# Windowed kNN graph convolution, then bidirectional row convolutional LSTM and normalisation

A Trainium2 kernel in raw Bass, and a series of changes to it. Each change is traced through the code, then its result is given.

The graph stage runs 32 groups of windows: the tensor engine forms similarity keys and edge products, the vector engine picks neighbours and takes maxima, the scalar engine applies Gelu, and Pool adds the residual; the scalar engine then writes the high part of the result into `xh`, and Pool the low part. A scan of 32 steps then runs in two directions `d`. In it PE sums `x_part` and `h_part` into `pz`, ACT takes the tanh values, DVE updates the cell and `h2`, and Pool writes `h2` back into `ht` for the next step. The sync queue loads weights and row copies, stores `h2` into `hist_d` and reloads it for the projection, whose output in `y_sb` is normalised and added to the residual. Every engine runs its own instruction stream, and only the named semaphores order one against another; SBUF bytes are reused through nested stacks of buffers.

## The inputs

The reference program's inputs, by name, type and shape:

~~~text
x: float32 [16, 48, 32, 32]
L0_conv_fc1_w: float32 [48, 48]
L0_conv_fc1_b: float32 [48]
L0_conv_fc1_s: float32 [48]
L0_conv_fc1_t: float32 [48]
L0_conv_ew: float32 [96, 96]
L0_conv_eb: float32 [96]
L0_conv_es: float32 [96]
L0_conv_et: float32 [96]
L0_conv_fc2_w: float32 [48, 96]
L0_conv_fc2_b: float32 [48]
L0_conv_fc2_s: float32 [48]
L0_conv_fc2_t: float32 [48]
L1_conv_w_f: float32 [192, 96, 3, 3]
L1_conv_b_f: float32 [192]
L1_conv_w_b: float32 [192, 96, 3, 3]
L1_conv_b_b: float32 [192]
L1_conv_w_proj: float32 [48, 96]
L1_conv_gamma: float32 [48]
L1_conv_beta: float32 [48]
~~~

## The kernel

This version passes the check below. Parts that the changes do not touch are left out, as marked.

~~~python
from contextlib import ExitStack
import concourse.bass as bass
from concourse import mybir
F32 = mybir.dt.float32
F32R = mybir.dt.float32r
U16 = mybir.dt.uint16
BF16 = mybir.dt.bfloat16
ALU = mybir.AluOpType
ACT = mybir.ActivationFunctionType
AX_X = mybir.AxisListType.X
P = 128
B, C, H, W = 16, 48, 32, 32
O = 2 * C
WS = 8
NODES = WS * WS
K = 9
KN = K - 1
PAIRS = B // 2
WROWS = H // WS
GROUPS = WROWS * PAIRS
WIN = 2 * (W // WS)
GN = WIN * NODES
HG = GN // 2
CHUNK = 512
CHUNKS = GROUPS * HG // CHUNK
HALF = 64
TOP = HALF + C
E9 = NODES * K
E8 = NODES * KN
Q = WIN // 2
SLOT = (W + 1) * B + 2
TAPS = 3
BX = B // 2
NX = BX * W
EPS = 1e-5
LOWEST = -3.0e38
def split(t):
    return t.rearrange("p (h n) -> p h n", h=2)
def build(nc, xs, xrow, w1, ones_sel, col1, jcol, wedge, edge_scale, edge_shift, ident9, w2, col2,
          wl, wp, gb, comb, out):
    y_d = nc.dram_tensor("y_d", [2, 2, C, GROUPS * HG], F32, kind="Internal").ap()
    xn_d = nc.dram_tensor("xn_d", [2, C + 1, GROUPS * HG], F32, kind="Internal").ap()
    idx_d = nc.dram_tensor("idx_d", [GROUPS, WIN, NODES, KN], U16, kind="Internal").ap()
    x1_d = nc.dram_tensor("x1_d", [H, C, B, W], F32, kind="Internal").ap()
    hist_d = nc.dram_tensor("hist_d", [H, 2, C, B, W], F32, kind="Internal").ap()
    with ExitStack() as ctx:
        def sem(name):
            return ctx.enter_context(nc.semaphore(name))
        def sb_in(stack):
            return lambda name, shape, dt: stack.enter_context(nc.sbuf_tensor(name, shape, dt))
# ... lines 51 to 57 left out
        with ExitStack() as sx:
# ... lines 59 to 71 left out
            pick = a("pick", [HALF, CHUNKS, HALF], F32R)
        with ExitStack() as sx:
            a = sb_in(sx)
            wl_raw = a("wl_raw", [P, 3, 2, 2, TAPS, TOP], F32)
            wl_head = a("wl_head", [P, 2, 2, TAPS, TOP], F32R)
            wl_rest = a("wl_rest", [P, 2, 2, 2, TAPS, TOP], F32R)
        x1r = sb("x1r", [P, H // 2, B * W], F32)
        w_xh = sb("w_xh", [P, 2, 2, 2, TAPS, TOP], F32R)
        w_e = sb("w_e", [P, 2, 2, TAPS, TOP], F32R)
        ht = sb("ht", [P, 2, SLOT], F32R)
        he = sb("he", [P, 2, SLOT], F32R)
        c2 = sb("c2", [P, 2, B * W], F32)
        with ExitStack() as s01:
            a = sb_in(s01)
            jcol_sb = a("jcol_sb", [P, 1], F32)
# ... lines 87 to 90 left out
            t2 = a("t2", [P, 2], F32)
            with ExitStack() as s1:
                a = sb_in(s1)
                y_hl = a("y_hl", [P, 2, GN], F32R)
                ib = a("ib", [P, 2, Q, E8], U16)
                with ExitStack() as s1w:
                    before_onehot = sb_in(s1w)
                    id_raw = before_onehot("id_raw", [P, E9], F32)
# ... lines 99 to 117 left out
        with ExitStack() as s2:
            a = sb_in(s2)
            wp_sb = a("wp_sb", [O, HALF], F32)
            gb_sb = a("gb_sb", [P, 2], F32)
            comb_sb = a("comb_sb", [P, 2, P], F32)
            bst = a("bst", [P, H // 2, 6], F32)
            mv = a("mv", [P, 2], F32)
            st = a("st", [P, 8], F32)
            a("past_edge_weights", [P, 240], F32)
            tif = a("tif", [P, 2, B * W], F32)
            tgo = a("tgo", [P, 2, B * W], F32)
            cu = a("cu", [P, 2, B * W], F32)
            cv = a("cv", [P, 2, B * W], F32)
            tc = a("tc", [P, 2, B * W], F32)
            h2 = a("h2", [P, 2, B * W], F32)
            hp = a("hp", [O, 2, 2, B * W], F32)
            y_sb = a("y_sb", [P, H // 2, B * W], F32)
        pz = ctx.enter_context(nc.psum_tensor("pz", [P, 4, 512], F32))
        p_edge = ctx.enter_context(nc.psum_tensor("p_edge", [P, 2, 512], F32))
        p_keys = ctx.enter_context(nc.psum_tensor("p_keys", [P, 512], F32))
        p_out = ctx.enter_context(nc.psum_tensor("p_out", [P, 512], F32))
        p_fc1 = (pz[:, 0], pz[:, 1], pz[:, 2])
        p_nrm = (p_keys, p_out)
        def p_inv(c):
            if c < CHUNKS // 2:
                return p_keys[:, :] if c % 2 else pz[:, 3]
            return pz[:, c % 4]
        p_y = (p_edge[:, 0], p_edge[:, 1])
        p_comb = p_keys
        names = """consts0 sel_here consts1 x_in0 x_in1 x_in2 x_in3 x_in4 x_in5 t1_ready table_here fc1_done y_ready y_sq_ready nrm_done
            y_hi_ready y_split y_stored0 y_stored1 y_stored2 y_stored3 nrm_ready norm_parts nrows_ready unit_ready pick_set t2_ready inv_mm xn_done
            xn_stored0 xn_stored1 xn_stored2 xn_stored3 zeros_set pads_set own_loaded edge_parts edge_w masks_set
            y_loaded0 y_loaded1 x_loaded0 x_loaded1 xres_loaded0 xres_loaded1 keys_done
            topk_parts topk_done idx_stored0 idx_stored1 idx_here onehots edge_mm edge_rest ab_high ab_low
            self_mm self_gel z_done gelus maxed self_maxed fc2_done z2_ready x1_sum x1_hi x1_split
            x1_stored0 x1_stored1 sp_passed dve_passed
            wl_loaded wl_scaled wl_split wl_moved scan_init gates tanh_if tanh_go cells cell_parts tanh_c
            pool_passed x_twin00 x_twin01 x_twin10 x_twin11 x_third0 x_third1
            h2_ready h_edge h_top h_lo hist0 hist1 consts2 wp_ready hp_loaded0 hp_loaded1 y_mm y_kept y_stats
            fold comb_mm stat x1r_pads x1r_loaded relus summed outs""".split()
        S = {n: sem(n) for n in names}
        block = ctx.enter_context(nc.Block())
        def reg(v, lo, n):
            return slice(v + lo, v + lo + n) if isinstance(v, int) else bass.ds(v + lo, n)
        def later(v, n=1):
            return not isinstance(v, int) or v >= n
        def nth(j, b, k):
            return j * 2 + (b + k), (b + k) % 2, j + (b + k) // 2
        def exists(g):
            return not isinstance(g, int) or 0 <= g < GROUPS
        def turns(engine, turn):
            for b in range(2):
                turn(0, b)
            with engine.Fori(1, GROUPS // 2 - 3) as j:
                for b in range(2):
                    turn(j, b)
            for j in range(GROUPS // 2 - 3, GROUPS // 2):
                for b in range(2):
                    turn(j, b)
        def passed(engine, name):
            engine.sem_inc(S[name], 1)
        def one_row(t, i):
            return t[:, reg(i, 0, 1)].rearrange("p o n -> p (o n)")
        def slots(first, g):
            wr, p = g // PAIRS, g % PAIRS
            return xh[first:first + C, reg(wr * WS, 0, WS), 0:(W + 1) * B] \
                .rearrange("c r (h n) -> c h r n", h=2)[:, :, :, reg(p * (W + 1), 1, W)]
        def by_row(t):
            return t.rearrange("c (h r w) -> c h r w", h=2, w=W)
        def h_slots(t, first, d):
            return t[first:first + C, d, 1:1 + (W + 1) * B].rearrange("p (b w) -> p b w", w=W + 1)[:, :, 0:W]
        def row_of(s, d):
            return s if d == 0 else s * -1 + (H - 1)
        @block.sync
        def _(sp):
# ... lines 193 to 195 left out
            for s in range(2):
                sp.dma_start(id_raw[HALF * s:HALF * s + HALF], ident9).then_inc(S["own_loaded"], 16)
            for dst, src in ((we_raw, wedge), (we_add, edge_shift)):
                sp.dma_start(dst[0:C], src[0:C]).then_inc(S["consts1"], 16)
                sp.dma_start(dst[C:O + 1], src[HALF:TOP + 1]).then_inc(S["consts1"], 16)
            sp.dma_start(we_mul[:], edge_scale.rearrange("(o n) -> o n", o=1).to_broadcast([P, O])) \
                .then_inc(S["consts1"], 16)
# ... lines 203 to 205 left out
            def store_y(c):
                sp.wait_ge(S["y_split"], c + 1)
                for h in range(2):
                    sp.dma_start(y_d[h, :, :, c * CHUNK:c * CHUNK + CHUNK].rearrange("q c n -> c q n"),
                                 y3[HALF * h:HALF * h + C, c % 4].bitcast(F32)).then_inc(S[f"y_stored{c % 4}"], 16)
            def store_unit(q):
                sp.wait_ge(S["unit_ready"], q + 1)
                for h in range(2):
                    dst = xn_d[h, C:C + 1].rearrange("o (q c n) -> (o q) c n", q=2, n=CHUNK)[q]
                    sp.dma_start(dst, unit[h::2, q]).then_inc(S[f"xn_stored{3 * q}"], 16)
            def store_xn(c):
                sp.wait_ge(S["xn_done"], c + 1)
                for h in range(2):
                    sp.dma_start(xn_d[h, 0:C, c * CHUNK:c * CHUNK + CHUNK], x_in[HALF * h:HALF * h + C, c]) \
                        .then_inc(S[f"xn_stored{min(c, 2) if c < CHUNKS // 2 else 3}"], 16)
            def load_y(g, b, n):
                if later(g, 2):
                    sp.wait_ge(S["self_mm"], g - 1)
                sp.dma_start(split(y_hl[0:O, b].bitcast(F32)),
                             y_d[:, :, :, reg(g * HG, 0, HG)].rearrange("h q c n -> (q c) h n")) \
                    .then_inc(S[f"y_loaded{b}"], 16)
            def load_keys(g, b, n):
                if later(g, 2):
                    sp.wait_ge(S["keys_done"], g - 1)
                for dst, rows in ((kl, C), (kr, C + 1)):
                    sp.dma_start(split(dst[0:rows, b]),
                                 xn_d[:, 0:rows, reg(g * HG, 0, HG)].rearrange("h c n -> c h n")) \
                        .then_inc(S[f"x_loaded{b}"], 16)
            def load_xres(g, b, n):
                if later(g, 2):
                    sp.wait_ge(S["x1_sum"], g - 1)
                sp.dma_start(kr[HALF:TOP, b], xrow[:, reg(g, 0, 1)].rearrange("c o n -> c (o n)")) \
                    .then_inc(S[f"xres_loaded{b}"], 16)
            def store_idx(g, b, n):
                sp.wait_ge(S["topk_done"], g + 1)
                sp.dma_start(idx_d[reg(g, 0, 1)].rearrange("o (t s) n k -> (o s n) t k", s=2), idx[:, b]) \
                    .then_inc(S[f"idx_stored{b}"], 16)
            def spread_idx(g, b, n):
                sp.wait_ge(S[f"idx_stored{b}"], n * 16 + 16)
                if later(g, 2):
                    sp.wait_ge(S["onehots"], g * 2 - 2)
                for s in range(2):
                    sp.dma_start(ib[HALF * s:HALF * s + HALF, b],
                                 idx_d[reg(g, 0, 1)].rearrange("o (t s) n k -> s o t (n k)", s=2)[s]
                                 .to_broadcast([HALF, Q, E8])).then_inc(S["idx_here"], 16)
# ... lines 251 to 290 left out
            store_unit(1)
            store_idx(1, 1, 0)
            for b in range(4):
                sp.wait_ge(S[f"y_stored{b}"], 32 * (CHUNKS // 4))
            store_xn(8)
            store_xn(9)
            spread_idx(1, 1, 0)
            sp.wait_ge(S["xn_stored2"], 32 * (CHUNKS // 2 - 2))
            load_keys(4, 0, 2)
            for c in range(10, CHUNKS):
                store_xn(c)
            load_y(2, 0, 1)
            store_idx(2, 0, 1)
            spread_idx(2, 0, 1)
            def load_scan_weights():
                for k, first, src, n in ((0, 0, HALF, C), (0, C, HALF, 16), (0, HALF, HALF, C), (0, TOP, HALF + 16, 16),
                                         (1, 0, 0, C + 1), (1, C + 1, C, 1), (1, C + 2, C + 2, 14), (1, HALF, 0, C),
                                         (1, TOP, HALF + 32, 16), (2, 0, 0, HALF), (2, HALF, 0, HALF)):
                    sp.dma_start(wl_raw[first:first + n, k], wl[src:src + n]).then_inc(S["wl_loaded"], 16)
            def move_scan_weights():
                sp.wait_ge(S["wl_split"], 4)
                for k, first, n in ((0, C, HALF - C), (0, TOP, P - TOP), (1, C + 1, 1), (1, TOP, P - TOP)):
                    sp.dma_start(w_xh[first:first + n, k].bitcast(F32), wl_rest[first:first + n, k].bitcast(F32)) \
                        .then_inc(S["wl_moved"], 16)
            def load_twins(s, d, b):
                row = row_of(s, d)
                for first, src in ((C, HALF), (TOP, HALF + 16)):
                    sp.dma_start(xh[first:first + 16, reg(row, 0, 1), 0:SLOT - 1].bitcast(F32),
                                 xh[src:src + 16, reg(row, 0, 1), 0:SLOT - 1].bitcast(F32)) \
                        .then_inc(S[f"x_twin{d}{b}"], 16)
            def load_third(s, d):
                if later(s):
                    sp.wait_ge(S["gates"], s * 4 + (2 * d - 2))
                src = xh[HALF + 32:TOP, reg(row_of(s, d), 0, 1), 0:SLOT - 1].rearrange("p o n -> p (o n)")
                sp.dma_start(ht[TOP:P, d, 0:SLOT - 1].bitcast(F32), src.bitcast(F32)) \
                    .then_inc(S[f"x_third{d}"], 16)
            def turn(j, b):
                if isinstance(j, int) and nth(j, b, 0)[0] == GROUPS - 6:
                    load_scan_weights()
                if isinstance(j, int) and nth(j, b, 0)[0] == GROUPS - 2:
                    for s in range(2):
                        load_twins(s, 0, s)
# ... lines 333 to 352 left out
            def store_h(s, d):
                sp.wait_ge(S["h2_ready"], s * 2 + (d + 1))
                dst = hist_d[reg(row_of(s, d), 0, 1), d].rearrange("o c b w -> (o c) (b w)")
                sp.dma_start(dst, h2[0:C, d]).then_inc(S[f"hist{d}"], 16)
            def load_h(s, b):
                for d in range(2):
                    sp.wait_ge(S[f"hist{d}"], s * 16 + 16)
                    passed(sp, "sp_passed")
                if later(s, H // 2 + 2):
                    sp.wait_ge(S["y_mm"], s - (H // 2 + 1))
                for q, row in ((0, s), (1, s * -1 + (H - 1))):
                    sp.dma_start(hp[:, b, q], hist_d[reg(row, 0, 1)].rearrange("o d c b w -> (o d c) (b w)")) \
                        .then_inc(S[f"hp_loaded{b}"], 16)
            def step(s, b):
                for d in range(2):
                    if not isinstance(s, int) or s + 1 < H:
                        load_third(s + 1, d)
                    if isinstance(s, int) and s + 2 < H // 2:
                        load_twins(s + 2, d, b)
                    store_h(s, d)
                if later(s, H // 2 + 1):
                    load_h(s - 1, 1 - b)
            step(0, 0)
            with sp.Fori(0, H // 4 - 2) as j:
                for b in range(2):
                    s = j * 2 + (1 + b)
                    for d in range(2):
                        load_third(s + 1, d)
                        load_twins(s + 2, d, 1 - b)
                        store_h(s, d)
            for s in range(13, 18):
                step(s, s % 2)
            with sp.Fori(0, H // 4 - 4) as j:
                for b in range(2):
                    step(j * 2 + (18 + b), b)
            sp.wait_ge(S["x1r_pads"], 1)
            with sp.Fori(0, 2) as j:
                for b in range(2):
                    i = j * 8 + 4 * b
# ... lines 392 to 400 left out
            load_h(31, 1)
            with sp.Fori(0, H // 8) as j:
                sp.wait_ge(S["summed"], j * 4 + 4)
                for q in range(2):
# ... lines 405 to 408 left out
        def _(pe):
            pe.wait_ge(S["consts0"], 32)
            def norms(c):
                q, at = c // (CHUNKS // 2), c % (CHUNKS // 2)
                pe.wait_ge(S["y_sq_ready"], c + 1)
                pe.matmul(p_nrm[q][0:CHUNKS, :], sel_sb[:, c, CHUNKS * q:CHUNKS * q + CHUNKS], y_sq[:, c % 3],
                          start=(at == 0), stop=(at == CHUNKS // 2 - 1)).then_inc(S["nrm_done"], 1)
            def chunk(c):
                if c in (0, 1, 2, 4, 8, 12):
                    pe.wait_ge(S[f"x_in{(0, 1, 2, 4, 8, 12).index(c)}"], 16)
                if c >= 3:
                    pe.wait_ge(S["y_sq_ready"], c - 2)
                pe.matmul(p_fc1[c % 3], w1_sb[0:TOP, :], one_row(x_in, c)[0:TOP], start=True, stop=True) \
                    .then_inc(S["fc1_done"], 1)
            def inverse(c):
                q, at = c // (CHUNKS // 2), c % (CHUNKS // 2)
                if at == 0:
                    pe.wait_ge(S["pick_set"], 2)
                    pe.wait_ge(S["nrows_ready"], 2 * q + 2)
                if c in (1, 2):
                    pe.wait_ge(S["nrm_ready"], 1)
                if q == 0 and c >= 2:
                    pe.wait_ge(S["xn_done"], c - 1)
                if q == 1 and at >= 4:
                    pe.wait_ge(S["xn_done"], c - 3)
                pe.matmul(p_inv(c), pick[0:C, 2 * at:2 * at + 2].rearrange("p h n -> p (h n)"), inv_hl[0:C],
                          start=True, stop=True).then_inc(S["inv_mm"], 1)
            def keys(g, b, n):
# ... lines 437 to 459 left out
            def edges_rest(g, b, n):
                pe.wait_ge(S["ab_high"], g + 1)
                for k in range(2):
                    mm = pe.matmul(p_edge[:, k, 0:4 * O], minus[:],
                                   ab_hi[:, b, 2 * k:2 * k + 2].rearrange("p q a o -> p (q a o)"),
                                   start=False, stop=True, skip_group_check=True)
                mm.then_inc(S["edge_rest"], 1)
# ... lines 467 to 490 left out
            def fc2(g, b, n):
                pe.wait_ge(S["self_maxed"], g + 1)
                pe.wait_ge(S["self_gel"], GROUPS if isinstance(g, int) and g + 3 > GROUPS else g + 3)
                pe.matmul(p_out[HALF:TOP, :], w2_sb[:, :], hmax[:, b], start=True, stop=True) \
                    .then_inc(S["fc2_done"], 1)
            def turn(j, b):
                def on(k, stage):
                    if exists(nth(j, b, k)[0]):
                        stage(*nth(j, b, k))
# ... lines 500 to 538 left out
            fc2(GROUPS - 1, 1, GROUPS // 2 - 1)
            def x_part(s, d, b, n=None):
                if later(s):
                    pe.wait_ge(S["tanh_if"], s * 2 + (d - 1))
                if n is not None:
                    pe.wait_ge(S[f"x_twin{d}{b}"], n * 32 + 32)
                for m in range(2):
                    if m and later(s):
                        pe.wait_ge(S["tanh_go"], s * 2 + (d - 1))
                    for t in range(TAPS):
                        rhs = xh[:, reg(row_of(s, d), 0, 1), t:t + (W + 1) * B] \
                            .rearrange("p o (b w) -> p (o b) w", w=W + 1)[:, :, 0:W]
                        pe.matmul(pz[0:TOP, 2 * d + m, :], w_xh[:, 0, d, m, t], rhs, start=(t == 0), stop=False)
            def h_part(s, d):
                if later(s):
                    pe.wait_ge(S["h_top"], s * 2 + (d - 1))
                    pe.wait_ge(S["h_edge"], s * 2 + (d - 1))
                def moving(t, rows, k):
                    return t[rows, d, k:k + (W + 1) * B].rearrange("p (b w) -> p b w", w=W + 1)[:, :, 0:W]
                for t in range(TAPS):
                    for m, src in ((0, ht), (1, he)):
                        rows = slice(HALF * m, HALF * m + C)
                        pe.matmul(pz[0:TOP, 2 * d + m, :], w_e[rows, d, m, t], moving(src, rows, t),
                                  start=False, stop=False)
                if later(s):
                    pe.wait_ge(S["h_lo"], s * 2 + (d - 1))
                pe.wait_ge(S[f"x_third{d}"], s * 16 + 16)
                for m in range(2):
                    for t in range(TAPS):
                        mm = pe.matmul(pz[0:TOP, 2 * d + m, :], w_xh[:, 1, d, m, t], moving(ht, slice(0, P), t),
                                       start=False, stop=(t == TAPS - 1))
                    mm.then_inc(S["gates"], 1)
            def project(i, b, n):
                pe.wait_ge(S[f"hp_loaded{b}"], n * 32 + 32)
                if later(i, 2):
                    pe.wait_ge(S["y_kept"], i - 1)
                for q in range(2):
                    mm = pe.matmul(p_y[b][HALF * q:HALF * q + HALF, :], wp_sb[:, :], hp[:, b, q],
                                   start=True, stop=True)
                mm.then_inc(S["y_mm"], 1)
            def step(s, b, n=None):
                h_part(s, 0)
                x_part(s, 1, b, n)
                h_part(s, 1)
                if s + 1 < H:
                    x_part(s + 1, 0, 1 - b)
                if later(s, H // 2 + 2):
                    project(s - (H // 2 + 2), b, (s - (H // 2 + 2)) // 2)
            pe.wait_ge(S["gelus"], 4 * GROUPS)
            pe.wait_ge(S["wl_split"], 4)
            pe.wait_ge(S["wl_moved"], 64)
            pe.wait_ge(S["zeros_set"], 2)
            x_part(0, 0, 0, 0)
            h_part(0, 0)
            pe.wait_ge(S["x1_split"], GROUPS)
            x_part(0, 1, 0, 0)
            h_part(0, 1)
            x_part(1, 0, 1, 0)
            with pe.Fori(0, H // 4 - 1) as j:
                for b in range(2):
                    s = j * 2 + (1 + b)
                    h_part(s, 0)
                    x_part(s, 1, 1 - b, j + b)
                    h_part(s, 1)
                    x_part(s + 1, 0, b, j + 1)
            step(15, 1, 7)
            step(16, 0)
            step(17, 1)
            pe.wait_ge(S["wp_ready"], 1)
            step(18, 0)
            step(19, 1)
            with pe.Fori(1, H // 4 - 2) as j:
                for b in range(2):
                    s = j * 2 + (18 + b)
                    h_part(s, 0)
                    x_part(s, 1, b)
                    h_part(s, 1)
                    x_part(s + 1, 0, 1 - b)
                    project(j * 2 + b, b, j)
            step(30, 0)
            step(31, 1)
            project(14, 0, 7)
            project(15, 1, 7)
            pe.wait_ge(S["fold"], 1)
            for q in range(2):
                mm = pe.matmul(p_comb[:, 4 * q:4 * q + 2], comb_sb[:, q], mv[:, :], start=True, stop=True)
            mm.then_inc(S["comb_mm"], 1)
        @block.scalar
        def _(act):
            parts = (0, 1, 2, 4, 8, 12, CHUNKS)
            for k in range(6):
                act.dma_start(x_in[0:TOP, parts[k]:parts[k + 1]], xs[:, parts[k]:parts[k + 1]]) \
                    .then_inc(S[f"x_in{k}"], 16)
            act.wait_ge(S["t1_ready"], 2)
            act.activation(t1_root[:], col1_sb[:, 1:2], ACT.Sqrt, scale=0.0).then_inc(S["table_here"], 1)
            def chunk(c):
# ... lines 635 to 641 left out
            def roots(q):
                act.wait_ge(S["nrm_done"], CHUNKS // 2 * (q + 1))
                if q:
                    act.wait_ge(S["nrows_ready"], 2)
                    act.wait_ge(S["unit_ready"], 1)
                act.activation(nrm[:], p_nrm[q][0:CHUNKS, :], ACT.Sqrt).then_inc(S["nrm_ready"], 1)
            def ab_high(g, b, n):
                act.wait_ge(S["edge_mm"], g + 1)
                if later(g, 2):
                    act.wait_ge(S["z_done"], g * 4 - 4)
                act.activation(ab_hi[:, b].rearrange("p (k q) a o -> p k (q a o)", k=2), p_edge[:, :, 0:4 * O],
                               ACT.Copy).then_inc(S["ab_high"], 1)
            def ab_low(g, b, n):
                act.wait_ge(S["edge_rest"], g + 1)
                act.activation(ab_lo[:, b].rearrange("p (k q) a o -> p k (q a o)", k=2), p_edge[:, :, 0:4 * O],
                               ACT.Copy).then_inc(S["ab_low"], 1)
            def self_gelu(g, b, n):
                act.wait_ge(S["self_mm"], g + 1)
                if later(g, 2):
                    act.wait_ge(S["self_maxed"], g - 1)
                act.activation(selfg[:, b], p_out[0:O, :], ACT.Gelu).then_inc(S["self_gel"], 1)
            def gelu(g, t):
                act.wait_ge(S["z_done"], g * 4 + (t + 1))
                if t >= 2 or later(g):
                    act.wait_ge(S["maxed"], g * 4 + (t - 1))
                act.activation(gel[:, t % 2], pz[0:O, 2 * (t % 2):2 * (t % 2) + 2, :], ACT.Gelu) \
                    .then_inc(S["gelus"], 1)
            def fc2_out(g, b, n):
                act.wait_ge(S["fc2_done"], g + 1)
                if later(g):
                    act.wait_ge(S["x1_sum"], g)
                act.activation(side[HALF:TOP], p_out[HALF:TOP, :], ACT.Identity, bias=t2[HALF:TOP, 1:2],
                               scale=col2_sb[HALF:TOP, 1:2]).then_inc(S["z2_ready"], 1)
            def x1_high(g, b, n):
                act.wait_ge(S["x1_sum"], g + 1)
                act.activation(slots(HALF, g), by_row(kl[HALF:TOP, b]), ACT.Copy).then_inc(S["x1_hi"], 1)
            def turn(j, b):
                def on(k, stage):
                    if exists(nth(j, b, k)[0]):
                        stage(*nth(j, b, k))
# ... lines 682 to 707 left out
            def tanh_i_f(s, d):
                act.wait_ge(S["gates"], s * 4 + (2 * d + 1))
                if later(s):
                    act.wait_ge(S["cell_parts"], s * 2 + (d - 1))
                act.activation(tif[0:TOP, d], pz[0:TOP, 2 * d, :], ACT.Tanh).then_inc(S["tanh_if"], 1)
            def tanh_g_o(s, d):
                act.wait_ge(S["gates"], s * 4 + (2 * d + 2))
                if later(s):
                    act.wait_ge(S["h2_ready"], s * 2 + (d - 1))
                act.activation(tgo[0:TOP, d], pz[0:TOP, 2 * d + 1, :], ACT.Tanh).then_inc(S["tanh_go"], 1)
            def tanh_cell(s, d):
                act.wait_ge(S["cells"], s * 2 + (d + 1))
                act.activation(tc[HALF:TOP, d], c2[HALF:TOP, d], ACT.Tanh, scale=0.5).then_inc(S["tanh_c"], 1)
            def h_edge(s, d):
                act.wait_ge(S["h2_ready"], s * 2 + (d + 1))
                act.activation(h_slots(he, HALF, d), h2[0:C, d].rearrange("p (b w) -> p b w", w=W), ACT.Copy) \
                    .then_inc(S["h_edge"], 1)
            def keep(i, b):
                act.wait_ge(S["y_mm"], i + 1)
                act.activation(one_row(y_sb, i), p_y[b], ACT.Copy).then_inc(S["y_kept"], 1)
            def step(s, b, projects=False):
                for d in range(2):
                    tanh_g_o(s, d)
                    if d == 0 and later(s):
                        h_edge(s - 1, 1)
                    if d == 1 and (not isinstance(s, int) or s + 1 < H):
                        h_edge(s, 0)
                    tanh_cell(s, d)
                    if d == 0:
                        tanh_i_f(s, 1)
                    elif not isinstance(s, int) or s + 1 < H:
                        tanh_i_f(s + 1, 0)
                    if d == 0 and projects:
                        keep(s - (H // 2 + 3), 1 - b)
# ... lines 742 to 763 left out
        def _(pool):
# ... lines 765 to 772 left out
            for s in range(2):
                rows = slice(32 * s, 32 * s + 32)
                pool.tensor_copy(pick[rows], own[rows, rows.start:rows.start + CHUNKS, 0:1]
                                 .to_broadcast([32, CHUNKS, HALF])).then_inc(S["pick_set"], 1)
                pool.wait_ge(S["pick_set"], s + 1)
            pool.wait_ge(S["consts1"], 8 * 16)
            EP = S["edge_parts"]
# ... lines 780 to 792 left out
            for s in range(2):
                rows = slice(HALF * s, HALF * s + HALF)
                for q in range(2):
                    pool.tensor_scalar(minus[rows, NODES * q:NODES * q + NODES], own[rows, :, q],
# ... lines 797 to 804 left out
            def pads():
# ... lines 806 to 808 left out
                pool.wait_ge(S["xn_stored3"], 32 * (CHUNKS // 2 + 1))
                for n, part in enumerate((slice(0, HALF), slice(HALF, P))):
                    pool.memset(xh[part, :, 0:(W + 1) * B + 1:W + 1].bitcast(F32), 0.0).then_inc(S["zeros_set"], 1)
                    pool.wait_ge(S["zeros_set"], n + 1)
            def scan_state():
                for k, (t, rows, v) in enumerate(((ht, slice(32, HALF), 1.0), (ht, slice(0, C), 0.0),
                                                  (ht, slice(HALF, TOP), 0.0), (he, slice(HALF, TOP), 0.0))):
                    pool.memset(t[rows].bitcast(F32), v).then_inc(S["pads_set"], 1)
                    pool.wait_ge(S["pads_set"], 5 + k)
                pool.memset(c2[HALF:P], 0.0).then_inc(S["pads_set"], 1)
                pool.wait_ge(S["pads_set"], 9)
            def scan_weights(part):
                def scaled(ap, n):
                    pool.tensor_scalar(ap, ap, 0.5, 1.0, ALU.mult, ALU.mult).then_inc(S["wl_scaled"], 1)
                    pool.wait_ge(S["wl_scaled"], n)
                pool.wait_ge(S["x1_sum"], GROUPS - 5 + part)
                if part == 0:
                    pool.wait_ge(S["wl_loaded"], 11 * 16)
                    for k in range(3):
                        scaled(wl_raw[:, k, :, 0], 2 * k + 1)
                        scaled(wl_raw[:, k, :, 1, :, HALF:TOP], 2 * k + 2)
                elif part == 1:
                    scaled(wl_raw[0:C, 1], 7)
                    scaled(wl_raw[HALF:TOP, 1], 8)
                    scaled(wl_raw[:, 2], 9)
                elif part == 2:
                    pool.tensor_copy(wl_head[:], wl_raw[:, 2]).then_inc(S["wl_split"], 1)
                    pool.tensor_copy(w_xh[:], wl_raw[:, 0:2]).then_inc(S["wl_split"], 1)
                    pool.wait_ge(S["wl_split"], 2)
                elif part == 3:
                    pool.tensor_tensor(w_e[:], wl_raw[:, 2], wl_head[:].bitcast(F32), ALU.subtract) \
                        .then_inc(S["wl_split"], 1)
                    pool.wait_ge(S["wl_split"], 3)
                else:
                    pool.tensor_tensor(wl_rest[:], wl_raw[:, 0:2], w_xh[:].bitcast(F32), ALU.subtract) \
                        .then_inc(S["wl_split"], 1)
                    pool.wait_ge(S["wl_split"], 4)
            def residual(g, b, n):
                pool.wait_ge(S["z2_ready"], g + 1)
                pool.wait_ge(S[f"xres_loaded{b}"], n * 16 + 16)
                if later(n):
                    pool.wait_ge(S[f"x1_stored{b}"], n * 32)
                pool.tensor_tensor(kl[HALF:TOP, b], side[HALF:TOP], kr[HALF:TOP, b], ALU.add) \
                    .then_inc(S["x1_sum"], 1)
            def x1_low(g, b, n):
                pool.wait_ge(S["x1_hi"], g + 1)
                pool.tensor_tensor(slots(0, g), by_row(kl[HALF:TOP, b]), slots(HALF, g).bitcast(F32),
                                   ALU.subtract).then_inc(S["x1_split"], 1)
            def turn(j, b):
                if exists(nth(j, b, 3)[0]):
                    pool.wait_ge(S["topk_done"], nth(j, b, 4)[0])
                for k, stage in ((-2, x1_low), (-1, residual)):
                    if exists(nth(j, b, k)[0]):
                        stage(*nth(j, b, k))
                if isinstance(j, int) and GROUPS - 5 <= nth(j, b, 0)[0]:
                    scan_weights(nth(j, b, 0)[0] - (GROUPS - 5))
            scan_state()
            pads()
            turns(pool, turn)
            x1_low(GROUPS - 2, 0, GROUPS // 2 - 1)
            residual(GROUPS - 1, 1, GROUPS // 2 - 1)
            x1_low(GROUPS - 1, 1, GROUPS // 2 - 1)
            def h_parts(s, d):
                pool.wait_ge(S["h2_ready"], s * 2 + (d + 1))
                passed(pool, "pool_passed")
                pool.tensor_copy(h_slots(ht, 0, d), h2[0:C, d].rearrange("p (b w) -> p b w", w=W)) \
                    .then_inc(S["h_top"], 1)
                pool.wait_ge(S["h_top"], s * 2 + (d + 1))
                pool.tensor_tensor(h_slots(ht, HALF, d), h2[0:C, d].rearrange("p (b w) -> p b w", w=W),
                                   h_slots(ht, 0, d).bitcast(F32), ALU.subtract).then_inc(S["h_lo"], 1)
            for d in range(2):
                h_parts(0, d)
            pool.wait_ge(S["wl_moved"], 64)
            pool.memset(x1r[32:HALF], 0.0).then_inc(S["x1r_pads"], 1)
            pool.wait_ge(S["x1r_pads"], 1)
            with pool.Fori(0, H // 2 - 1) as j:
                for b in range(2):
                    for d in range(2):
                        h_parts(j * 2 + (1 + b), d)
        @block.vector
        def _(dve):
# ... lines 890 to 918 left out
            def normed(c):
                dve.wait_ge(S["inv_mm"], c + 1)
                dve.tensor_tensor(x_in[:, c], x_in[:, c], p_inv(c), ALU.mult).then_inc(S["xn_done"], 1)
            TP = S["topk_parts"]
            keys_of = [p_keys[:, NODES * t:NODES * t + NODES] for t in range(Q)]
            def topk(g, b, n, part):
                if part == 0:
                    dve.wait_ge(S["keys_done"], g + 1)
                    passed(dve, "dve_passed")
                    for t in range(Q):
                        ins = dve.max(val8[:, t], keys_of[t])
# ... lines 930 to 932 left out
                if later(n):
                    dve.wait_ge(S[f"idx_stored{b}"], n * 16)
                passed(dve, "dve_passed")
                for t in range(Q):
                    ins = dve.max_index(idx[:, b, t], val8[:, t], keys_of[t])
                ins.then_inc(S["topk_done"], 1)
            def one_hot(g, b, n, half):
                if half == 0:
                    dve.wait_ge(S["idx_here"], g * 32 + 32)
                    if later(g, 2):
                        dve.wait_ge(S["z_done"], g * 4 - 4)
                dve.tensor_scalar(onehot[:, b, 2 * half:2 * half + 2], ib[:, b, 2 * half:2 * half + 2],
                                  jcol_sb[:, 0:1], None, ALU.is_equal).then_inc(S["onehots"], 1)
            def self_max(g, b, n):
                dve.wait_ge(S["self_gel"], g + 1)
                dve.wait_ge(S["maxed"], g * 4 + 4)
                dve.tensor_tensor(hmax[:, b], hmax[:, b], selfg[:, b], ALU.max).then_inc(S["self_maxed"], 1)
# ... lines 950 to 957 left out
            def turn(j, b):
                now = nth(j, b, 0)
                def on(k, stage, *part):
                    if exists(nth(j, b, k)[0]):
                        stage(*nth(j, b, k), *part)
# ... lines 963 to 1021 left out
            def stats(i):
                dve.wait_ge(S["y_kept"], i + 1)
                dve.bn_stats(one_row(bst, i), one_row(y_sb, i)).then_inc(S["y_stats"], 1)
            def step(s, projects=False):
                for d in range(2):
                    cell(s, d)
                    if d == 1 and projects:
                        stats(s - (H // 2 + 3))
# ... lines 1030 to 1048 left out
            ST = S["stat"]
# ... lines 1050 to 1063 left out
            dve.wait_ge(S["x1r_loaded"], 16 * (H // 2 + 4))
            with dve.Fori(0, H // 4) as j:
                dve.wait_ge(S["relus"], j * 2 + 2)
                for k in range(2):
                    row = one_row(y_sb, j * 2 + k)[0:TOP]
                    dve.tensor_tensor(row, row, one_row(x1r, j * 2 + k)[0:TOP], ALU.add).then_inc(S["summed"], 1)
def kernel(**inputs):
    import numpy as np
    import concourse.bacc as bacc
    from concourse.bass_utils import run_bass_kernel_spmd
    f = {k: np.asarray(v) for k, v in inputs.items()}
    z = np.zeros
    def halves(cols):
        t = z((P, cols.shape[1]), np.float32)
        t[0:C] = t[HALF:TOP] = cols
        return t
    x = f["x"].reshape(2, PAIRS, C, WROWS, WS, W // WS, WS)
    xs = z((TOP, CHUNKS, CHUNK), np.float32)
    by_window = x.transpose(0, 2, 3, 1, 5, 4, 6).reshape(2, C, CHUNKS, CHUNK)
    xs[0:C], xs[HALF:TOP] = by_window[0], by_window[1]
    xrow = x.transpose(2, 3, 1, 0, 4, 5, 6).reshape(C, GROUPS, GN)
    w1 = z((P, P), np.float32)
    w1[0:C, 0:C] = w1[HALF:TOP, HALF:TOP] = f["L0_conv_fc1_w"].T
    ones_sel = z((P, CHUNKS, 2 * CHUNKS), np.float32)
    for c in range(CHUNKS):
        ones_sel[0:C, c, 2 * c] = ones_sel[HALF:TOP, c, 2 * c + 1] = 1.0
    col1 = halves(np.stack([f["L0_conv_fc1_b"], f["L0_conv_fc1_s"], f["L0_conv_fc1_t"]], 1))
    col2 = halves(np.stack([f["L0_conv_fc2_b"], f["L0_conv_fc2_s"], f["L0_conv_fc2_t"]], 1))
    jcol = (np.arange(P, dtype=np.float32) % NODES).reshape(P, 1)
    ewt = f["L0_conv_ew"].T.reshape(2, C, O)
    wedge = z((P, 2, O), np.float32)
    wedge[0:C] = wedge[HALF:TOP] = ewt.transpose(1, 0, 2)
    wedge[TOP, 0] = f["L0_conv_eb"]
    edge_shift = z((P, 2, O), np.float32)
    edge_shift[TOP, 0] = f["L0_conv_et"]
    ident9 = np.repeat(np.eye(NODES, dtype=np.float32), K, axis=1)
    w2 = np.ascontiguousarray(f["L0_conv_fc2_w"].T)
    wl = z((P, 2, 2, TAPS, TOP), np.float32)
    for d, (wn, bn) in enumerate((("L1_conv_w_f", "L1_conv_b_f"), ("L1_conv_w_b", "L1_conv_b_b"))):
        mid = f[wn][:, :, 1, :].reshape(4, C, 2, C, TAPS)
        for gate in range(4):
            m, at = gate // 2, HALF * (gate % 2)
            t = mid[gate].transpose(1, 2, 3, 0)
            wl[HALF:TOP, d, m, :, at:at + C] = t[0]
            wl[0:C, d, m, :, at:at + C] = t[1]
            wl[C, d, m, 1, at:at + C] = f[bn].reshape(4, C)[gate]
    wp = z((O, HALF), np.float32)
    wp[:, 0:C] = f["L1_conv_w_proj"].T
    gb = halves(np.stack([f["L1_conv_gamma"], f["L1_conv_beta"]], 1))
    comb = z((P, 2, P), np.float32)
    for c in range(HALF):
        for q in range(2):
            for r in range(2):
                comb[HALF * q + c, 0, HALF * r + c] = 0.5
                comb[HALF * q + c, 1, HALF * r + c] = 0.5 - q
    arrays = dict(xs=xs, xrow=xrow, w1=w1, ones_sel=ones_sel, col1=col1, jcol=jcol, wedge=wedge,
                  edge_scale=f["L0_conv_es"], edge_shift=edge_shift, ident9=ident9, w2=w2, col2=col2,
                  wl=wl, wp=wp, gb=gb, comb=comb)
    arrays = {k: np.ascontiguousarray(v) for k, v in arrays.items()}
    nc = bacc.Bacc("TRN2", target_bir_lowering=False, num_devices=1)
    aps = {k: nc.dram_tensor(k, v.shape, F32, kind="ExternalInput").ap()
           for k, v in arrays.items()}
    out = nc.dram_tensor("out", (2, C, H // 2, B * W), F32, kind="ExternalOutput").ap()
    build(nc, **aps, out=out)
    r = run_bass_kernel_spmd(nc, [arrays], core_ids=[0])
    lower, upper = r.results[0]["out"].reshape(2, C, H // 2, B, W)
    return np.concatenate([upper[:, ::-1], lower], 1).transpose(2, 0, 1, 3)
~~~

## The check

Each version is built for the chip and then run in the instruction-level simulator with its race detector on. The run must end, and the outputs must be finite and agree with the reference within bounds. A version can fail by a data race (a PSUM bank conflict among them), a semaphore race, a deadlock, NaN or inf, wrong values, a read of memory that it has not written, or a refusal by the build. The simulator fills memory that was never written with NaN and refuses most reads of bytes that still belong to an earlier tile.

## Change 1, to the kernel above

~~~diff
--- before.py
+++ after.py
@@ -303,10 +303,7 @@
             store_idx(2, 0, 1)
             spread_idx(2, 0, 1)
             def load_scan_weights():
-                for k, first, src, n in ((0, 0, HALF, C), (0, C, HALF, 16), (0, HALF, HALF, C), (0, TOP, HALF + 16, 16),
-                                         (1, 0, 0, C + 1), (1, C + 1, C, 1), (1, C + 2, C + 2, 14), (1, HALF, 0, C),
-                                         (1, TOP, HALF + 32, 16), (2, 0, 0, HALF), (2, HALF, 0, HALF)):
-                    sp.dma_start(wl_raw[first:first + n, k], wl[src:src + n]).then_inc(S["wl_loaded"], 16)
+                sp.dma_start(wl_raw[:], wl).then_inc(S["wl_loaded"], 16)
             def move_scan_weights():
                 sp.wait_ge(S["wl_split"], 4)
                 for k, first, n in ((0, C, HALF - C), (0, TOP, P - TOP), (1, C + 1, 1), (1, TOP, P - TOP)):
@@ -823,7 +820,7 @@
                     pool.wait_ge(S["wl_scaled"], n)
                 pool.wait_ge(S["x1_sum"], GROUPS - 5 + part)
                 if part == 0:
-                    pool.wait_ge(S["wl_loaded"], 11 * 16)
+                    pool.wait_ge(S["wl_loaded"], 16)
                     for k in range(3):
                         scaled(wl_raw[:, k, :, 0], 2 * k + 1)
                         scaled(wl_raw[:, k, :, 1, :, HALF:TOP], 2 * k + 2)
@@ -1098,15 +1095,20 @@
     edge_shift[TOP, 0] = f["L0_conv_et"]
     ident9 = np.repeat(np.eye(NODES, dtype=np.float32), K, axis=1)
     w2 = np.ascontiguousarray(f["L0_conv_fc2_w"].T)
-    wl = z((P, 2, 2, TAPS, TOP), np.float32)
+    wl = z((P, 3, 2, 2, TAPS, TOP), np.float32)
     for d, (wn, bn) in enumerate((("L1_conv_w_f", "L1_conv_b_f"), ("L1_conv_w_b", "L1_conv_b_b"))):
         mid = f[wn][:, :, 1, :].reshape(4, C, 2, C, TAPS)
         for gate in range(4):
             m, at = gate // 2, HALF * (gate % 2)
-            t = mid[gate].transpose(1, 2, 3, 0)
-            wl[HALF:TOP, d, m, :, at:at + C] = t[0]
-            wl[0:C, d, m, :, at:at + C] = t[1]
-            wl[C, d, m, 1, at:at + C] = f[bn].reshape(4, C)[gate]
+            wx, wh = mid[gate].transpose(1, 2, 3, 0)
+            cols = slice(at, at + C)
+            wl[0:C, 0, d, m, :, cols] = wl[HALF:TOP, 0, d, m, :, cols] = wx
+            wl[C:HALF, 0, d, m, :, cols] = wx[0:16]
+            wl[TOP:P, 0, d, m, :, cols] = wx[16:32]
+            wl[TOP:P, 1, d, m, :, cols] = wx[32:48]
+            for k in (1, 2):
+                wl[0:C, k, d, m, :, cols] = wl[HALF:TOP, k, d, m, :, cols] = wh
+            wl[C:C + 2, 1, d, m, 1, cols] = f[bn].reshape(4, C)[gate]
     wp = z((O, HALF), np.float32)
     wp[:, 0:C] = f["L1_conv_w_proj"].T
     gb = halves(np.stack([f["L1_conv_gamma"], f["L1_conv_beta"]], 1))
~~~

The host now lays out `wl` in the three-slot form of `wl_raw`, and `load_scan_weights` fills `wl_raw` with one DMA where eleven stood, with Pool's wait on `wl_loaded` lowered to 16. Two things are to be checked: whether every row of `wl` that a matmul uses holds what the eleven DMAs placed there, and whether `wl_loaded` at 16 means all of `wl_raw` has landed.

`w_xh` is copied from slots 0 and 1 of `wl_raw`, and matmuls read all its 128 rows. In slot 0 the eleven DMAs put `wx` in rows 0–47 and 64–111, its inputs 0–15 in 48–63 and 16–31 in 112–127. In slot 1 they put `wh` in 0–47 and 64–111, the bias in 48 and 49, zeros in 50–63 and `wx` inputs 32–47 in 112–127. The host lines place the same; `wl[C:C + 2, 1, d, m, 1, cols]` is rows 48 and 49. Slot 2 loses bias rows 48 and 112, but `h_part` reads `w_e` at `slice(HALF * m, HALF * m + C)`, rows 0–47 or 64–111.

`sp.dma_start(wl_raw[:], wl)` writes the bytes that the eleven covered together, in the same turn. It adds 16 to `wl_loaded`, and the Trainium skill's page "DMA: Bandwidth & Descriptors" states that the full 16 means all data has landed. Only this DMA counts there, so no other can make up the 16. Pool waits for it before the first `scaled`.

Verdict: it passes the check.

Result: the version passed the check.

## Change 2, on top of change 1

~~~diff
--- before.py
+++ after.py
@@ -364,13 +364,13 @@
                 for d in range(2):
                     if not isinstance(s, int) or s + 1 < H:
                         load_third(s + 1, d)
-                    if isinstance(s, int) and s + 2 < H // 2:
+                    if not isinstance(s, int) or s + 2 < H:
                         load_twins(s + 2, d, b)
                     store_h(s, d)
                 if later(s, H // 2 + 1):
                     load_h(s - 1, 1 - b)
             step(0, 0)
-            with sp.Fori(0, H // 4 - 2) as j:
+            with sp.Fori(0, H // 4) as j:
                 for b in range(2):
                     s = j * 2 + (1 + b)
                     for d in range(2):
~~~

On the sync queue, `step` now calls `load_twins` up to `s + 2 < H`, and the first scan `Fori` makes `H // 4` trips, with `range(13, 18)` kept after it. Two things are to be checked: whether `load_third` and `store_h` run exactly once for each `s` and `d`, and whether each `load_twins` write to `xh` is ordered against the `x_part` reads of that row.

`H // 4` is 8, so `s = j * 2 + (1 + b)` runs from 1 to 16, and `range(13, 18)` then takes 13 to 16 again. The repeated `store_h(13, 0)` finds `h2_ready` already past 27 and copies a later step's `h2` into `hist_d` row 13. That is a fault, but it stands after the loop.

`x_part(15, 1)` reads row 16, and `load_twins(16, 0, 0)` at j = 6, b = 1 now rewrites that row's partitions 48–63 and 112–127 without waiting for the read. An earlier access decides: `load_twins(15, 1, 1)` at j = 6, b = 0 writes the same bytes, since `row_of(15, 1)` is 16.

Between these calls SP waits for `h2_ready` at 28 and `gates` at 58. The latter covers 29 `h_part` calls, through `h_part(14, 0)`; PE's last `x_twin11` wait before it is `x_part(13, 1, 1, 6)` at 224. The s = 15 copy ends at 256, which neither wait covers. The Trainium skill's DMA page says a shared queue does not order writes. Both copies carry the same source rows, so this race alone would not harm a chip; the repeated `store_h` would.

Verdict: it fails with a data race.

Result: the version failed with a data race.

~~~text
RaceCondition: Single-core race (core 0)
WRITE(xh) without proper synchronization with prior op WRITE(xh) that updates x_twin11 to 240, but this WRITE only waited on x_twin11 >= 224. Both are SDMA packets (numbered per (queue, engine) ring, over the whole run, in the order their producers registered them): prior is packets on HWDGE queue of SP (qSPDynamicHW) engines 0,1,2,3,4,5,6,7,8,9,10,11,12,13,14,15 (#496 on engine 0); current is packets on HWDGE queue of SP (qSPDynamicHW) engines 0,1,2,3,4,5,6,7,8,9,10,11,12,13,14,15 (#500 on engine 0): same ring (engine 0), but no packet from #496 up to (not including) #500 carries DMB or WB, a [cut]
[cut]
~~~

## Change 3, on top of change 1

~~~diff
--- before.py
+++ after.py
@@ -598,22 +598,20 @@
                     x_part(s, 1, 1 - b, j + b)
                     h_part(s, 1)
                     x_part(s + 1, 0, b, j + 1)
-            step(15, 1, 7)
-            step(16, 0)
-            step(17, 1)
+            step(17, 1, 8)
             pe.wait_ge(S["wp_ready"], 1)
-            step(18, 0)
-            step(19, 1)
+            step(18, 0, 9)
+            step(19, 1, 9)
             with pe.Fori(1, H // 4 - 2) as j:
                 for b in range(2):
                     s = j * 2 + (18 + b)
                     h_part(s, 0)
-                    x_part(s, 1, b)
+                    x_part(s, 1, b, j + 9)
                     h_part(s, 1)
-                    x_part(s + 1, 0, 1 - b)
+                    x_part(s + 1, 0, 1 - b, j + (9 + b))
                     project(j * 2 + b, b, j)
-            step(30, 0)
-            step(31, 1)
+            step(30, 0, 15)
+            step(31, 1, 15)
             project(14, 0, 7)
             project(15, 1, 7)
             pe.wait_ge(S["fold"], 1)
~~~

On the tensor engine, the calls `step(15, 1, 7)` and `step(16, 0)` are removed, `step(17, 1)` gains an `n`, and most of the later `x_part` calls also wait on `x_twin`. Two things are to be checked: whether `load_twins` issues enough DMAs for each `x_twin` semaphore to reach every awaited count, and whether `h_part` and `x_part` run once for every `s` and `d`.

`x_twin01` is raised by `load_twins` for s = 1 in SP's `turn`, for the odd s from 3 to 13 in the `Fori` and for 15 in `step(13, 1)`: eight calls of two DMAs, 256 in all. The new `x_part(s + 1, 0, 1 - b, j + (9 + b))` asks for 352 at j = 1, b = 0. That count is never reached, but PE stops earlier.

PE's first `Fori` makes 7 trips and ends with `h_part(14, 1)` and `x_part(15, 0)`. With step 0 that is 30 `h_part` calls, so `gates` is 60. Steps 15 and 16 are gone, and `step(17, 1, 8)` opens with `h_part(17, 0)`, which waits for `h_top` at 33.

Pool has raised `h_top` to 30, and its next call, `h_parts(15, 0)`, needs `h2_ready` at 31. DVE makes that `h2` from the tanh results of step 15. ACT stands at `tanh_i_f(15, 0)`, which waits for `gates` at 61. Only another `h_part` on PE raises `gates`, and it lies behind the wait at 33. PE, Pool, DVE and ACT wait in a circle.

Verdict: it deadlocks.

Result: the version deadlocked.

~~~text
DeadlockException: Deadlock detected!
simulate(): machine quiescent with 5 timeline(s) still parked — deadlock:
  Core 0: DVE waits for ACT, ACT waits for PE, PE waits for PL, PL waits for DVE.
  The program has branches, so an instruction said to be still to come may never run.
  Core 0: DVE is stuck at I-4581 (RegisterAlu, just before kernel.py:1003): tanh_if (Sem177) is 30 and must be >= 31. ACT I-3452 (Activation, kernel.py:707) adds 1 on each pass of its loop, and ACT is stuck in that loop at I-5115; 16 more instructions would add to it.
  Core 0: ACT is stuck at I-5115 (FusedRegOps, just before kernel.py:707): gates (Sem176) is 60 and must be >= 61. PE I-2495 (Matmult, kernel.py:565) would add 1, but comes 10 instructions after I-2484, where PE is stuck; 27 more instructions would add to it.
[cut]
~~~

## Change 4, on top of change 1

~~~diff
--- before.py
+++ after.py
@@ -831,15 +831,13 @@
                 elif part == 2:
                     pool.tensor_copy(wl_head[:], wl_raw[:, 2]).then_inc(S["wl_split"], 1)
                     pool.tensor_copy(w_xh[:], wl_raw[:, 0:2]).then_inc(S["wl_split"], 1)
+                elif part == 3:
                     pool.wait_ge(S["wl_split"], 2)
-                elif part == 3:
                     pool.tensor_tensor(w_e[:], wl_raw[:, 2], wl_head[:].bitcast(F32), ALU.subtract) \
                         .then_inc(S["wl_split"], 1)
-                    pool.wait_ge(S["wl_split"], 3)
                 else:
                     pool.tensor_tensor(wl_rest[:], wl_raw[:, 0:2], w_xh[:].bitcast(F32), ALU.subtract) \
                         .then_inc(S["wl_split"], 1)
-                    pool.wait_ge(S["wl_split"], 4)
             def residual(g, b, n):
                 pool.wait_ge(S["z2_ready"], g + 1)
                 pool.wait_ge(S[f"xres_loaded{b}"], n * 16 + 16)
@@ -867,7 +865,6 @@
             x1_low(GROUPS - 1, 1, GROUPS // 2 - 1)
             def h_parts(s, d):
                 pool.wait_ge(S["h2_ready"], s * 2 + (d + 1))
-                passed(pool, "pool_passed")
                 pool.tensor_copy(h_slots(ht, 0, d), h2[0:C, d].rearrange("p (b w) -> p b w", w=W)) \
                     .then_inc(S["h_top"], 1)
                 pool.wait_ge(S["h_top"], s * 2 + (d + 1))
~~~

Pool's wait for `wl_split` at 2 moves to the start of part 3, its waits at 3 and 4 go, and `h_parts` loses its `pool_passed` increment. Two things are to be checked: whether every later access to `wl_raw`, `w_xh`, `w_e` and `wl_rest` or their bytes still follows the Pool instructions concerned, and whether `h_parts` stays ordered after `h2_ready` without `pool_passed`.

`wl_split` still gains one from each of four instructions. The `w_e` and `wl_rest` subtractions follow Pool's wait at 2, and `move_scan_weights` and PE wait for all 4, so the weights themselves arrive in order. In `h_parts` the wait on `h2_ready` still stands directly before the copy on Pool's queue. What decides is the Pool instruction that follows the copies.

Part 2 runs in the turn of group 29. After `x1_sum` reaches 29 it issues the `wl_head` and `w_xh` copies over 128 partitions, and now ends without a wait. The next turn's `x1_low(28)` waits for `x1_hi` at 29, which depends only on `residual(28)`, issued ahead of both copies.

The Trainium skill's page "GPSIMD Engine Reference" says a core starts the next instruction once its own share is finished. `x1_low` writes from partition 0 and reads from 64, so core 0 can read partitions 64–79 while core 4 still reads them for `w_xh`. Two Q7 cores that read the same 16 partitions at once can corrupt data, as the message below says, so this Pool race can harm a chip too. Parts 3 and 4 leave the same gap, later.

Verdict: it fails with a data race.

Result: the version failed with a data race.

~~~text
RaceCondition: Serialization hazard (Pool instruction with Q7 core 4 reading SBUF partitions 64-79 then Pool instruction with Q7 core 0 reading SBUF partitions 64-79): the earlier instruction is Pool instruction #101 and engine Pool is only synchronized with Pool instructions through #99 when the current instruction issues; two Q7 cores both reading, or both writing, the same 16 SBUF partitions at the same time can corrupt data and hang the Pool engine (seen on trn2 hardware). Make the Pool engine wait for the earlier instruction's completion before it issues the current one.
Earlier instruction:
I-4052 :  PL TensorCopy out=[dt.float32r@w_xh_set:[[2688, 128], [1, 2688]]] in=[dt.float32@wl_raw_set:[[4032, 128], [1, 2688]]]  update:S[wl_split]++1
Current instruction:
[cut]
~~~
